# A change to a kernel

A Trainium2 kernel in Tile. Each change is traced through the code before it is run; then its result is given, and at the end why.

## The inputs

From the reference program:

~~~python
kernel_name = 'mk_conv_preact_d2_conv_nchw512_769f76'
~~~

The reference program's inputs, by name, type and shape:

~~~text
x: float32 [2, 512, 64, 64]
L0_conv_dw_w: float32 [512, 1, 3, 3]
L0_conv_dw_b: float32 [512]
L0_conv_ln_g: float32 [512]
L0_conv_ln_b: float32 [512]
L0_conv_off_w: float32 [512, 288]
L0_conv_off_b: float32 [288]
L0_conv_mask_w: float32 [512, 144]
L0_conv_mask_b: float32 [144]
L0_conv_in_w: float32 [512, 512]
L0_conv_in_b: float32 [512]
L0_conv_out_w: float32 [512, 512]
L0_conv_out_b: float32 [512]
L1_conv_Wq: float32 [64, 512]
L1_conv_Wk: float32 [64, 512]
L1_conv_Wv: float32 [512, 512]
L1_conv_align_w: float32 [64]
L1_conv_Wfc: float32 [512, 512]
L1_conv_bfc: float32 [512]
L1_conv_gamma: float32 [512]
L1_conv_beta: float32 [512]
~~~

## The kernel

This version passes the check below. Parts that the changes do not touch are left out, as marked.

~~~python
from collections import deque
from contextlib import ExitStack
from itertools import zip_longest
import concourse.bass as bass
import concourse.tile as tile
from concourse import mybir
from concourse.masks import make_identity
from concourse._compat import with_exitstack
F32 = mybir.dt.float32
I32 = mybir.dt.int32
AF = mybir.ActivationFunctionType
ALU = mybir.AluOpType
# ... lines 13 to 24 left out
G = 16
# ... lines 26 to 39 left out
def general_path(ctx: ExitStack, tc: tile.TileContext, t_in: dict, out: bass.AP):
# ... lines 41 to 78 left out
    with ExitStack() as l0:
# ... lines 80 to 83 left out
        sm = l0.enter_context(tc.tile_pool(name="l0small", bufs=2))
# ... lines 85 to 107 left out
        def build_table(n):
            for kb in range(KB):
                raw = []
                st = sm.tile([P, 8, 6], F32, name="gn_st")
                for h in range(2):
# ... lines 113 to 116 left out
                    raw.append(t)
# ... lines 118 to 236 left out
        urgent, lazy = deque(), deque()
        def step(queue):
            while queue:
                try:
                    next(queue[0])
                    return
                except StopIteration:
                    queue.popleft()
        def drain(queue):
            while queue:
                step(queue)
        lazy.append(build_table(0))
# ... lines 249 to 251 left out
        for n in range(NB):
            for t in range(NT):
# ... lines 254 to 258 left out
                if sub == 1 and ch + 1 < NCH:
                    urgent.append(features(n, ch + 1))
                if t == NT - 6 and n + 1 < NB:
                    drain(urgent)
                    lazy.append(build_table(n + 1))
                if t + 1 < NT:
                    urgent.append(sampling(n, t + 1))
                idx, wt = points.pop((n, t))
                acc = sm.tile([P, G, CG], F32, name="acc")
                for g in range(G):
# ... lines 269 to 279 left out
                    step(urgent)
                    step(lazy)
# ... lines 282 to 305 left out
    with ExitStack() as l1:
# ... lines 307 to 312 left out
        with ExitStack() as at:
            aw = at.enter_context(tc.tile_pool(name="l1w", bufs=1))
            kv = at.enter_context(tc.tile_pool(name="l1kv", bufs=1))
            wk2 = at.enter_context(tc.tile_pool(name="l1work", bufs=2))
            ps = at.enter_context(tc.tile_pool(name="l1ps", bufs=2, space=PSUM))
# ... lines 318 to 337 left out
            for n in range(NB):
# ... lines 339 to 346 left out
                for ch in range(NCH):
# ... lines 348 to 354 left out
                    xs.append(xt)
# ... lines 356 to 394 left out
                for qb in range(NCH):
# ... lines 396 to 436 left out
                    else:
                        last.append(ct)
# ... lines 439 to 467 left out
PR, PC = 4, 8
# ... lines 469 to 472 left out
NW = 25
NSEQ = NB * NCH
# ... lines 475 to 477 left out
LEAD = 4
SCORE_MAX = 6.0
@with_exitstack
def kernel_body(ctx: ExitStack, tc: tile.TileContext, t_in: dict, out: bass.AP):
    nc = tc.nc
    keep = ctx.enter_context(tc.tile_pool(name="keep", bufs=1))
    far = keep.tile([P, NSEQ], F32, name="far")
    sums = keep.tile([P, 2, 4 * G], F32, name="sums")
    nc.vector.memset(sums, 0.0)
# ... lines 487 to 491 left out
    again = window_path(tc, t_in, out, far, sums, al, beyond)
# ... lines 493 to 495 left out
def window_path(
    ctx: ExitStack, tc: tile.TileContext, t_in: dict, out: bass.AP, far: bass.AP, sums: bass.AP, al_max: bass.AP,
    beyond: bass.AP,
):
# ... lines 500 to 507 left out
    q_d = [[dram.tile([DQ, 2, CH], F32, name=f"wq{n}_{k}") for k in range(NCH // 2)] for n in range(NB)]
    v_d = [[dram.tile([7, P, 7, P], F32, name=f"wv{n}_{g}") for g in range(NG)] for n in range(NB)]
# ... lines 510 to 548 left out
    def group_norm(mv, k, small, psum):
        result = []
        for _ in group_norm_steps(mv, k, small, psum, result):
            pass
        return result
    with ExitStack() as l0:
# ... lines 555 to 557 left out
        sm = l0.enter_context(tc.tile_pool(name="w0small", bufs=1))
# ... lines 559 to 591 left out
        wf = [io.tile([P, C], F32, tag="res", name="wf", bufs=4) for _ in range(KB)]
# ... lines 593 to 615 left out
        def image_stats(n):
            mv = sm.tile([P, KB, 2], F32, name="gn_mv")
            room = [early[:, 0], early[:, 1], io.tile([P, CH], F32, name="xraw")] if n else []
            pieces, ahead = deque((kb, h) for kb in range(KB) for h in range(NCH)), deque()
            def refill():
                while len(ahead) < 3 and pieces:
                    k2, h2 = pieces.popleft()
                    ahead.append(room[len(pieces) % 3])
# ... lines 624 to 627 left out
            for kb in range(KB):
                st = sm.tile([P, NCH, 6], F32, name="gn_st")
                for h in range(NCH):
                    if n == 0:
                        t = img[kb][:, h * CH : (h + 1) * CH]
                    else:
                        refill()
                        t = ahead.popleft()
# ... lines 636 to 645 left out
        def project(i):
# ... lines 647 to 650 left out
            raws = deque()
            def read(kb):
                if i < 3:
                    raws.append(img[kb][:, lo * W : hi * W].rearrange("p (r c) -> p r c", c=W))
                else:
                    t = io.tile([P, ROWS + 2, W], F32, name="raw", bufs=3)
                    nc.sync.dma_start(t[:, : hi - lo, :].rearrange("p r c -> p (r c)"), x_v[n, :, kb, lo * W : hi * W])
                    raws.append(t[:, : hi - lo, :])
# ... lines 659 to 665 left out
            for kb in range(KB):
                nc.scalar.activation(
                    xn[:, kb, r0 : r0 + hi - lo, :], raws.popleft(),
# ... lines 669 to 751 left out
        def weights(i):
# ... lines 753 to 786 left out
            nc.vector.tensor_add(sums[:, 0], sums[:, 0], sx)
            nc.vector.tensor_add(sums[:, 1], sums[:, 1], rs)
# ... lines 789 to 806 left out
            at = sm.tile([P, G, 4, 32], F32, tag="tx", name="at")
            for b in range(4):
                part = slice(4 * b, 4 * b + 4)
                nc.scalar.copy(
                    at.rearrange("p g t w -> p w t g")[:, :NW, :, part],
# ... lines 812 to 814 left out
            for b in range(4):
                pt = ps.tile([P, 4, P], F32, tag="mm", name="p_tr")
                for g in range(4):
                    nc.tensor.transpose(pt[:, g, :], at[:, 4 * b + g].rearrange("p t w -> p (t w)"), ident)
# ... lines 819 to 831 left out
        def sample(i):
            n, ch = divmod(i, NCH)
            at = [awT[32 * t : 32 * t + NW].rearrange("w g (c s r p) -> w c r g s p", c=2, s=2, r=PR) for t in range(4)]
            for d0 in range(0, PR * PC, 4):
                pb = ps.tile([P, 4, 2 * PX * G], F32, tag="big", bufs=2, name="pb")
                for k in (0, 2, 1, 3):
                    r, c = divmod(d0 + k, PC)
                    off, t = SEL0 - (r * SX + c), c // 2
                    nc.tensor.matmul(
                        pb[:SN, k, :], sel[32 * t : 32 * t + NW, off : off + SN], at[t][:, c % 2, r], start=True, stop=True
# ... lines 842 to 883 left out
        def run(*generators):
            for gen in generators:
                for _ in gen:
                    pass
        class Chain:
            def __init__(self, stage, i):
                self.steps = stage(i) if 0 <= i < NSEQ else iter(())
            def __call__(self, steps=1):
                for _ in range(steps):
                    next(self.steps, None)
            def rest(self):
                for _ in self.steps:
# ... lines 896 to 952 left out
        def next_to_last(y, v, m, w):
# ... lines 954 to 960 left out
            for _ in range(4):
# ... lines 962 to 970 left out
        def last_period(y, v, m, _):
# ... lines 972 to 978 left out
            for _ in range(8):
                m()
                next(norm, None)
            for _ in norm:
# ... lines 983 to 1005 left out
        later, y, f = image_stats(1), Chain(sample, NSEQ), Chain(features, 2)
        def more():
            next(later, None)
        with tc.manual_schedule():
# ... lines 1010 to 1033 left out
            for _ in range(6):
# ... lines 1035 to 1043 left out
            for _ in range(3):
# ... lines 1045 to 1054 left out
            for _ in range(3):
# ... lines 1056 to 1067 left out
            for i in range(NSEQ):
                if i == NCH - 3:
                    run(later)
# ... lines 1071 to 1083 left out
    with ExitStack() as l1, tc.manual_schedule():
# ... lines 1085 to 1096 left out
        def ring_piece(name):
            taken.append(name)
            return piece(name)
        waiting = deque((n, qb, h) for h in range(2) for n in reversed(range(NB)) for qb in range(NCH))
        ready, free, stored = deque(), deque(), deque()
# ... lines 1102 to 1116 left out
        behind = deque()
        def store(queue):
            n, qb, h, ct = behind.popleft()
            queue.dma_start(out_v[n, :, 2 * h : 2 * h + 2, qb * CH : (qb + 1) * CH], ct)
        def put_out(late=False, queue=nc.scalar):
            n, qb, h, ct, xr = ready.popleft()
# ... lines 1123 to 1128 left out
            while behind:
                store(queue)
            nc.vector.tensor_add(ct, ct, xr)
            if late:
                behind.append((n, qb, h, ct))
            else:
                nc.gpsimd.dma_start(out_v[n, :, 2 * h : 2 * h + 2, qb * CH : (qb + 1) * CH], ct)
            free.append(xr)
            stored.append(ct)
            if len(stored) > 3:
                free.append(stored.popleft())
        def refill(queue):
            while waiting and len(free) > 1:
                fetch(lambda name: free.popleft(), queue)
        def fetch(new, queue):
            n, qb, h = waiting.popleft()
            xr = new("xr")
            queue.dma_start(xr, x1_d[n][qb][:, 2 * h : 2 * h + 2, :])
            ct = None
            if n + 1 < NB or qb < NCH - 2:
                ct = new("cr")
                queue.dma_start(ct, c_d[n][qb][:, 2 * h : 2 * h + 2, :])
            ready.append((n, qb, h, ct, xr))
        with ExitStack() as inner:
            wk = inner.enter_context(tc.tile_pool(name="w1work", bufs=1))
            ps = inner.enter_context(tc.tile_pool(name="w1ps", bufs=1, space=PSUM))
            def bank(name):
                return ps.tile([P, 4, HQ], F32, tag="A", name=name, bufs=4)
            def pair_bank(name):
                return bank(name).rearrange("p (a s) q -> p a (s q)", a=2)
            class Bank:
                def tile(self, shape, dtype, tag, name):
                    return pair_bank(name)[:, 0, :]
            ones = bnp.tile([P, P], F32, name="ones_k")
            nc.vector.memset(ones, 1.0)
            def normalize(t, k0, sc, bi):
                for r in range(2):
                    k = k0 + r
                    nc.scalar.activation(
                        t[:, r, :], t[:, r, :], AF.Identity, bias=bi[:, k : k + 1], scale=sc[:, k : k + 1]
                    )
            def load_chunk(n, ch, queue, name="xt"):
                halves = [piece(name) for _ in range(2)]
                for h in range(2):
                    queue.dma_start(halves[h], x1_d[n][ch][:, 2 * h : 2 * h + 2, :])
                return halves
            def load_pixels(n, i, queue):
                return [load_chunk(n, 2 * i + h, queue) for h in range(2)]
            def sum_pixels(engine, pair):
                (a_lo, a_hi), (b_lo, b_hi) = pair
                s = [piece("xs") for _ in range(4)]
                engine.tensor_add(s[0], b_lo, b_hi)
                engine.tensor_sub(s[1], s[0], a_lo)
                engine.tensor_sub(s[2], a_lo, b_lo)
                engine.tensor_sub(s[3], a_hi, s[1])
                return s
            def value_output(queue):
                t = [piece("wc") for _ in range(2)]
                for j in range(2):
                    queue.dma_start(t[j], wc_d[:, 2 * j : 2 * j + 2, :])
                return t
            def sum_value_output(wc):
                b = [x.rearrange("p r (l c) -> p l r c", l=2) for x in wc]
                t = [piece("wcs", (P, 2, 2, HC)) for _ in range(2)]
                nc.vector.tensor_sub(t[0][:, 0], b[0][:, 1], b[0][:, 0])
                nc.vector.tensor_sub(t[0][:, 1], b[1][:, 1], t[0][:, 0])
                nc.vector.tensor_sub(t[1][:, 0], b[1][:, 1], b[0][:, 1])
                nc.vector.tensor_sub(t[1][:, 1], t[0][:, 1], b[1][:, 0])
                return t
            def filling(even, odd, store, room=None):
                def finish(x, at, k):
                    if room:
                        o = room("vsum", (P, 2, 3, P))[:, :k]
                    else:
                        o = wk.tile([P, 2, 3, P], F32, tag="tt", name="vsum", bufs=LEAD + 1)[:, :k]
                    nc.vector.tensor_sub(o[:, :, 0, :], x[:, :, 0, :], x[:, :, 1, :])
                    nc.vector.tensor_add(
                        o[:, :, 1:3, :], o[:, :, 0, :].unsqueeze(2).to_broadcast([P, k, 2, P]), x[:, :, 2:4, :]
                    )
                    to = store[at : at + k].rearrange("j p b m -> p j b m")
                    nc.sync.dma_start(to[:, :, 0:4, :], x)
                    nc.sync.dma_start(to[:, :, 4:7, :], o)
# ... lines 1211 to 1224 stand in the diff
                nc.vector.tensor_sub(odd, odd, mid.to_broadcast([P, 2, 4, P]))
                yield
                finish(odd, 5, 2)
            def key_tile():
                return lent.tile([P, NCH // 2, CH], F32, tag="keys", name="keys")
            def query_tile():
                return lent.tile([P, 2, CH], F32, tag="q", name="q")
            keys = key_tile()
            def load_queries(n, k):
                q = query_tile()
                for h in range(2):
                    nc.gpsimd.dma_start(q[h * DQ : (h + 1) * DQ], q_d[n][k])
                return q
            class Chunk:
                def __init__(self, n, k):
                    self.n, self.k = n, k
# ... lines 1241 to 1246 stand in the diff
            PLACE = (0, 2, 4, 1, 5, 3, 6)
            rin = wk.tile([P, 2, CH], F32, name="rin")
            def blocks(t):
                return t.rearrange("p a (s q) -> p (a s) q", s=2)
            def transform(t):
                x = blocks(t)
                nc.vector.tensor_sub(x[:, 1], x[:, 1], x[:, 0])
            def produce(c, key, g):
                h, qh = ROW[key]
                for k in (g, g + 1):
                    i, u = divmod(k, 2)
                    p = pair_bank("pS")
                    for a in range(2):
                        r = slice(a * DQ, (a + 1) * DQ)
                        nc.tensor.matmul(
                            p[:, a, :], keys[r, i, (2 * u + h) * P : (2 * u + h + 1) * P], c.q[r, qh, :],
                            start=True, stop=True,
                        )
                    e = piece("e")
                    nc.scalar.activation(e.rearrange("p a q -> p (a q)"), p.rearrange("p a q -> p (a q)"), AF.Exp)
                    c.e[key, k] = e
            def add_total(c, qh, t, direct=False):
                parts = c.tot.setdefault(qh, [])
                if len(parts) == 2:
                    if direct:
                        nc.vector.tensor_add(parts[0], parts[0], t)
                    else:
                        nc.gpsimd.dma_start(parts[0], t, accum_op=ALU.add)
                        parts.reverse()
                else:
                    parts.append(piece("tot"))
                    nc.gpsimd.dma_start(parts[-1], t)
            def second_row(c, g):
                t0, t1 = c.e["e0", g], c.e["e1", g]
                nc.vector.tensor_sub(t0, t1, t0)
                nc.vector.tensor_add(t1, t1, c.e["e3", g])
                if g < NG:
                    add_total(c, 1, t1, g + 2 >= NG)
            def settle(c, key, g, direct=False):
                for k in (g, g + 1):
# ... lines 1287 to 1293 stand in the diff
                t, u = c.tot[qh]
                nc.vector.tensor_add(t, t, u)
            def total(c, qh):
                t = c.tot[qh][0]
                nc.vector.tensor_add(t[:, 1, :], t[:, 1, :], t[:, 0, :])
                nc.vector.tensor_add(t[:, 1, HQ:], t[:, 1, HQ:], t[:, 0, :HQ])
            def spread_total(c, qh):
                p = pair_bank("pr")[:, 0, :]
                nc.tensor.matmul(p, ones, c.tot.pop(qh)[0][:, 1, :], start=True, stop=True)
                scale_residual(c, qh, p)
                nc.scalar.copy(rin[:, qh, :], p)
            def load_residual(c, qh):
                x = load_chunk(c.n, 2 * c.k + qh, nc.gpsimd, "xq")
                for h in range(2):
                    c.e[f"e{2 * h + qh}", NG] = x[h]
            def norm_residual(c, qh):
                for h in range(2):
                    normalize(c.e[f"e{2 * h + qh}", NG], 2 * h, *norms[c.n])
            def scale_residual(c, qh, p):
                for h in range(2):
                    t = c.e[f"e{2 * h + qh}", NG]
                    nc.vector.tensor_mul(t, t, p.unsqueeze(1).to_broadcast([P, 2, CH]))
                    transform(t)
                if qh:
                    second_row(c, NG)
            def inner_sums(c, p, g):
                x = blocks(c.e[c.order[p][0], g])
                t = wk.tile([P, 3, HQ], F32, name="tt", bufs=LEAD + 1)
                nc.vector.tensor_sub(t[:, 0], x[:, 1], x[:, 3])
                nc.vector.tensor_add(t[:, 1:3], t[:, 0].unsqueeze(1).to_broadcast([P, 2, HQ]), x[:, 0:3:2])
                return t
            def load_values(c, p, g, queue):
                n, j = c.n, PLACE[c.order[p][1]]
                t = wk.tile([P, 7, P], F32, name="v", bufs=4)
                k = 4 if plain(c, p) else 7
                queue.dma_start(t[:, :k], (v_d[n][g][j] if g < NG else w_d[j])[:, :k])
                return t
            def plain(c, p):
                return c.end and p >= 5
            def fourth_block(v):
                nc.vector.tensor_sub(v[:, 4], v[:, 1], v[:, 3])
            def plain_products(c, p, g, v):
                ax, ay = c.acc
                x = blocks(c.e[c.order[p][0], g])
                for out, blk, op, first, final in (
                    (ax[:, 0], 0, x[:, 0], True, False), (ax[:, 1], 2, x[:, 2], False, True),
                    (ax[:, 2], 0, x[:, 1], True, False), (ax[:, 2], 2, x[:, 3], False, True),
                    (ay[:, 1], 3, x[:, 2], True, False), (ay[:, 2], 3, x[:, 3], True, False),
                    (ay[:, 0], 4, x[:, 0], False, True), (ay[:, 2], 4, x[:, 1], False, True),
                ):
                    nc.tensor.matmul(out, v[:, blk, :], op, start=(first and g == 0), stop=(final and g == NG))
            def products(c, p, g, v, t):
                if g == 0:
                    c.acc = bank("accx"), bank("accy")
                if plain(c, p):
                    plain_products(c, p, g, v)
                    return
                ax, ay = c.acc
                x = blocks(c.e[c.order[p][0], g])
                for out, blk, op, first, final in (
                    (ax[:, 0], 0, x[:, 0], True, False), (ax[:, 1], 2, x[:, 2], False, True),
                    (ax[:, 2], 4, t[:, 0], True, True),
                    (ay[:, 0], 3, t[:, 2], True, False), (ay[:, 1], 1, x[:, 1], False, True),
                    (ay[:, 2], 5, x[:, 3], True, False), (ay[:, 3], 6, t[:, 1], False, True),
                ):
                    nc.tensor.matmul(out, v[:, blk, :], op, start=(first and g == 0), stop=(final and g == NG))
            def first_copy(c):
                ax, ay = c.acc
                u = wk.tile([P, HQ], F32, name="u")
                nc.scalar.copy(u, ax[:, 0])
                return u
            def last_half(c, t, ch, qh, r):
                cb = 2 * ch + r
                nc.vector.tensor_mul(t[:, r, :], t[:, r, :], rin[:, qh, :])
                nc.scalar.activation(t[:, r, :], t[:, r, :], AF.Identity, bias=bfc[:, cb : cb + 1])
            def last_stats(c, t, ch, qh):
                kept[2 * c.k + qh, ch] = t
                for r in range(2):
                    nc.vector.bn_stats(bst[:, 2 * ch + r, c.n * NCH + 2 * c.k + qh, :], t[:, r, :])
            def finish(c, t, ch, qh):
                if not c.end:
                    nc.vector.tensor_mul(t, t, rin[:, qh, :].unsqueeze(1).to_broadcast([P, 2, CH]))
                for r in range(2):
                    cb = 2 * ch + r
                    if c.end:
                        nc.vector.tensor_mul(t[:, r, :], t[:, r, :], rin[:, qh, :])
                    nc.scalar.activation(t[:, r, :], t[:, r, :], AF.Identity, bias=bfc[:, cb : cb + 1])
                qb = 2 * c.k + qh
                if c.n + 1 == NB and c.k + 1 == NCH // 2:
                    kept[qb, ch] = t
                else:
                    nc.scalar.dma_start(c_d[c.n][qb][:, 2 * ch : 2 * ch + 2, :], t)
                yield
                for r in range(2):
                    nc.vector.bn_stats(bst[:, 2 * ch + r, c.n * NCH + qb, :], t[:, r, :])
            def collect(c, p, u, acc):
                ax, ay = acc
                m, form = c.m, c.order[p][1]
                if plain(c, p):
# ... lines 1393 to 1407 left out
                    else:
# ... lines 1409 to 1412 left out
                        yield from finish(c, most, 1, 1)
# ... lines 1414 to 1417 left out
                nc.vector.tensor_add(y[:, 0:2], u.unsqueeze(1).to_broadcast(bc), ax[:, 1:3])
                nc.vector.tensor_add(y[:, 2:4], y[:, 1].unsqueeze(1).to_broadcast(bc), ay[:, 0:2])
                nc.vector.tensor_add(y[:, 1], y[:, 3], ay[:, 2])
                nc.vector.tensor_sub(y[:, 2:4], y[:, 2:4], ay[:, 3].unsqueeze(1).to_broadcast(bc))
                yield
                if form == 0:
                    m["all"] = t
                elif form == 1:
                    nc.vector.tensor_add(t, t, m["all"])
                    for _ in range(7):
                        yield
                    yield from finish(c, t, 0, 0)
                elif form == 4:
                    nc.vector.tensor_add(t, t, m["all"])
                    m["high"] = t
                    if c.end:
                        m["low"] = m["all"]
                    m.pop("all")
                elif form == 2:
                    nc.vector.tensor_add(m["low"], m["low"], t)
                    nc.vector.tensor_add(m["high"], m["high"], t)
                elif form == 3:
                    high = m.pop("high")
                    nc.vector.tensor_add(high, high, t)
                    if c.end:
                        yield from finish(c, high, 0, 1)
                        nc.vector.tensor_add(t, t, m["low"])
                        m["most"] = t
                    else:
                        nc.vector.tensor_add(t, t, m["low"])
                        yield
                        for _ in zip_longest(finish(c, high, 0, 1), finish(c, t, 1, 1)):
                            yield
                elif form == 6:
                    if c.end:
                        most = m.pop("most")
                        nc.vector.tensor_add(most, most, t)
                        nc.vector.tensor_add(m["low"], m["low"], t)
                        yield
                        yield from finish(c, most, 1, 1)
                    else:
                        nc.vector.tensor_add(t, t, m["all"])
                        m["low"] = t
                else:
                    nc.vector.tensor_add(t, t, m.pop("low"))
                    yield
                    yield from finish(c, t, 1, 0)
            EVENTS = {}
            for key, slots in (
                ("e0", (-16, -14, -12, -10)), ("e2", (-7, -5, -3, -1)), ("e3", (2, 4, 6, 8)), ("e1", (11, 13, 15, 20))
            ):
                for k, l in enumerate(slots):
                    EVENTS.setdefault(l, []).append((key, 2 * k))
            class Attention:
                def __init__(self, n):
                    self.n = n
                    self.chunks = [Chunk(n, k) for k in range(NCH // 2)]
                    self.v, self.t, self.open, self.ends = {}, {}, [], []
                def before(self, l, c):
                    for done in self.open:
                        settle(*done)
                    self.open = []
                    for key, g in EVENTS.get(l, ()):
                        produce(c, key, g)
                        self.open.append((c, key, g))
                def sums(self, s):
                    if s < NCH // 2 * SLOTS:
                        k, l = divmod(s, SLOTS)
                        p, g = divmod(l, NG + 1)
                        self.t[s] = None if plain(self.chunks[k], p) else inner_sums(self.chunks[k], p, g)
                def fetch(self, s):
                    if s < NCH // 2 * SLOTS:
                        k, l = divmod(s, SLOTS)
                        self.v[s] = load_values(
                            self.chunks[k], *divmod(l, NG + 1), nc.scalar if s < 6 else nc.sync
                        )
                def at(self, l, c, s):
                    if l in (-7, 17):
# ... lines 1496 to 1503 stand in the diff
                        self.sums(s + 2)
                    up, down = l - (22 if c.end else 30), l - (28 if c.end else 40)
                    if 0 <= up <= NG:
                        nc.vector.tensor_add(c.e["e3", up], c.e["e0", up], c.e["e3", up])
                    if 0 <= down <= NG:
                        nc.vector.tensor_sub(c.e["e2", down], c.e["e2", down], c.e["e3", down])
                def slot(self, s):
                    k, l = divmod(s, SLOTS)
                    c = self.chunks[k]
                    nxt = self.chunks[k + 1] if k + 1 < NCH // 2 else None
                    self.fetch(s + 3)
                    if l % (NG + 1) == 0 and self.ends:
                        next(self.ends[-1], None)
                    if l == 20:
                        merge(c, 1)
                    self.before(l, c)
                    if nxt and l >= 43:
                        if l == 43:
                            nxt.q = load_queries(self.n, k + 1)
                        self.before(l - SLOTS, nxt)
                        self.at(l - SLOTS, nxt, s)
                    self.at(l, c, s)
                    if l == 21:
                        total(c, 1)
# ... lines 1528 to 1534 stand in the diff
                    if l + 1 < SLOTS and plain(c, (l + 1) // (NG + 1)):
                        fourth_block(self.v[s + 1])
                    products(c, p, g, self.v.pop(s), self.t.pop(s))
                    for e in self.ends[:-1] if g == 0 else self.ends:
                        next(e, None)
                    if g == NG:
                        self.ends = self.ends[-1:] + [
                            collect(c, p, None if plain(c, p) else first_copy(c), c.acc)
                        ]
                def rest(self):
                    for e in self.ends:
                        for _ in e:
                            pass
            def check(l):
                if l == 8:
                    nc.vector.tensor_reduce(over[:, 0:1], far, AX.X, ALU.max)
                    nc.vector.tensor_scalar(over[:, 0:1], over[:, 0:1], 0.0, 2.0, ALU.is_gt, ALU.mult)
                    nc.vector.tensor_reduce(over[:, 1:2], sums, AX.XY, ALU.max)
                    nc.vector.tensor_scalar(over[:, 1:2], over[:, 1:2], SUM_MAX, 2.0, ALU.is_gt, ALU.mult)
                    nc.vector.tensor_max(over[:, 0:1], over[:, 0:1], over[:, 1:2])
                if l == 11:
                    p = pair_bank("p_over")[:, 0, :]
                    nc.tensor.transpose(p[0:1, 0:P], over[:, 0:1], ident)
                    nc.tensor.matmul(p[0:1, P : P + 1], al_max[:, 1:2], al_max[:, 0:1], start=True, stop=True)
                    flag.append(p)
                if l == 12:
                    p = flag.pop()
                    most = over[0:1, 2:3]
                    nc.vector.tensor_reduce(most, p[0:1, 0 : P + 1], AX.X, ALU.max)
                    nc.vector.tensor_scalar(beyond, most, 1.0, None, ALU.is_gt)
            def values(t, pair, s, wc, wcs, x, between):
                cols = slice(t * P, (t + 1) * P)
                (a_lo, a_hi), (b_lo, b_hi) = pair
                bx, by = bank("pvx"), bank("pvy")
                def product(out, a, b):
                    for r in range(2):
                        nc.tensor.matmul(out, a[:, r, cols], b[:, r, :], start=(r == 0), stop=(r == 1))
                product(bx[:, 0], a_lo, wc[0][:, :, :HC])
                product(bx[:, 1], a_hi, wc[1][:, :, :HC])
                product(bx[:, 2], s[1], wcs[0][:, 1])
                u = piece("u", (P, 4, HQ))
                nc.scalar.copy(u[:, 0], bx[:, 0])
                product(by[:, 1], s[2], wcs[1][:, 0])
                product(by[:, 2], s[0], wcs[0][:, 0])
                product(by[:, 0], s[3], wc[1][:, :, HC:])
                product(by[:, 3], b_hi, wcs[1][:, 1])
                va, vb = [x[:, j].rearrange("p (k c) m -> p k (c m)", k=2) for j in range(2)]
                bc = [P, 2, HQ]
                nc.vector.tensor_add(va[:, 0], u[:, 0], bx[:, 1])
                nc.vector.tensor_add(u[:, 1], u[:, 0], bx[:, 2])
                between(1)
                nc.vector.tensor_add(u[:, 2:4], u[:, 1].unsqueeze(1).to_broadcast(bc), by[:, 1:3])
                nc.vector.tensor_add(vb, u[:, 3].unsqueeze(1).to_broadcast(bc), by[:, 0:2])
                nc.vector.tensor_sub(va[:, 1], u[:, 2], by[:, 3])
                between(2)
            pixels = {i: [[piece("xt") for _ in range(2)] for _ in range(2)] for i in range(2)}
            def fill_pixels(i, h, r, queue):
                queue.dma_start(pixels[i][h][r], x1_d[0][2 * i + h][:, 2 * r : 2 * r + 2, :])
            fill_pixels(0, 0, 0, nc.gpsimd)
            for h in range(2):
                for r in range(2):
                    fill_pixels(1, h, r, nc.sync)
            for h, r in ((0, 1), (1, 0), (1, 1)):
                fill_pixels(0, h, r, nc.gpsimd)
            wc = value_output(nc.gpsimd)
            weights = [piece("wform", (P, 2, 4, P)) for _ in range(2)]
            for h in range(2):
                for j in range(2):
                    nc.sync.dma_start(
                        weights[h][:, j].rearrange("p (r c) m -> p r (c m)", r=2),
                        t_in["wfcT"].rearrange("(h r p) m -> h p r m", p=P, r=2)[h][:, :, j * HC : (j + 1) * HC],
                    )
            def second_norm():
                mv = bnp.tile([P, KB, 2], F32, name="mv2")
                for k in range(KB):
                    nc.vector.bn_aggr(mv[:, k, :], stats2[1][:, k, :, :].rearrange("p a b -> p (a b)"))
                yield
                yield from group_norm_steps(mv, KB, bnp, Bank(), norms[1])
            norms = [norm0, []]
            later = second_norm()
            for x in pixels[0]:
                for h in range(2):
                    normalize(x[h], 2 * h, *norms[0])
            psums = {0: sum_pixels(nc.vector, pixels[0])}
            wcs = sum_value_output(wc)
            fill = deque([filling(*weights, w_d)])
            def step(count):
                while fill and count:
                    if next(fill[0], 0) == 0:
                        fill.popleft()
                    else:
                        count -= 1
            EARLY = {
                (1, 1): ("e0", 0), (1, 3): ("e0", 2), (2, 1): ("e0", 4), (2, 3): ("e2", 0),
                (3, 0): ("e0", 6), (3, 1): ("e2", 2), (3, 2): ("e2", 4), (3, 3): ("e2", 6),
            }
            for n in range(NB):
                at = Attention(n)
                first = at.chunks[0]
                for i in range(NCH // 2):
                    if 0 < i < 3 or n and i == 0:
                        k = i + 1 if i else 1
                        pixels[k] = load_pixels(n, k, nc.gpsimd)
                    pk = pair_bank("pk")
                    for h in range(2):
                        for kb in range(KB):
                            nc.tensor.matmul(
                                pk[:, h, :], wkq[:, kb, h : h + 2].rearrange("p h d -> p (h d)"),
                                pixels[i][h][kb // 2][:, kb % 2, :], start=(kb == 0), stop=(kb == KB - 1),
                            )
                    qt = piece("qt", (P, CH))
                    for h in range(2):
                        rk, rq = slice(h * DQ, (h + 1) * DQ), slice((1 - h) * DQ, (2 - h) * DQ)
                        nc.scalar.activation(qt[rq], pk[rq, h, :], AF.Tanh)
                        nc.scalar.activation(keys[rk, i, :], pk[rk, h, :], AF.Tanh)
                    nc.scalar.activation(qt, qt, AF.Identity, scale=al)
                    for h in range(2):
                        nc.scalar.dma_start(q_d[n][i][:, h, :], qt[(1 - h) * DQ : (2 - h) * DQ, :])
                    if i == 0:
                        first.q = load_queries(n, 0)
                    if i:
                        psums[i] = sum_pixels(nc.vector, pixels[i])
                    for t in range(4):
                        if t % 2 == 0:
# ... lines 1659 to 1664 stand in the diff
                                    settle(*done)
                                produce(first, *event)
                                at.open = [(first, *event, i == 3)]
                            step(2)
                        values(t, pixels[i], psums[i], wc, wcs, raw[-1], between)
                        if t in (1, 2) and i + 1 < NCH // 2:
                            for h in range(2):
                                normalize(pixels[i + 1][t - 1][h], 2 * h, *norms[n])
                        if t % 2:
                            g = 2 * i + t // 2
                            fill.append(filling(*raw, v_d[n][g], piece if g + 1 == NG else None))
                        if i == 3 and t == 2:
                            for s in range(3):
# ... lines 1678 to 1693 stand in the diff
                    if n + 1 < NB:
                        if l == 47:
                            pixels[0] = load_pixels(n + 1, 0, nc.gpsimd)
                        if l == 49:
                            wc = value_output(nc.sync)
                        if l == 51:
                            wcs = sum_value_output(wc)
                        if l in (52, 53):
                            for h in range(2):
                                normalize(pixels[0][l - 52][h], 2 * h, *norms[n + 1])
                        if l == 55:
                            psums[0] = sum_pixels(nc.vector, pixels[0])
                    if n + 1 == NB:
                        check(l)
                    if n + 1 == NB and l >= 22:
                        if l == 47:
                            for _ in batch_norm(0):
                                pass
                        if l > 47:
                            put_out(True, nc.scalar if l < SLOTS - 3 else nc.sync)
                        if l == 57:
                            put_out(True)
                        if l > 49:
                            refill(nc.gpsimd)
                        if l == 22:
                            room = key_tile()
                            spare = deque((room[:, 0:2], room[:, 2:4]))
                        live = 3 + sum(last + g >= l for last in (28, 36, 45, 54) for g in range(NG + 1))
                        if waiting and (spare or live + len(taken) + 2 <= 37):
                            fetch(lambda name: spare.popleft() if spare else ring_piece(name), nc.gpsimd)
                if n + 1 == NB:
                    while waiting and len(taken) + 2 <= 34:
                        fetch(ring_piece, nc.sync)
                    for _ in at.ends.pop():
                        pass
                    refill(nc.sync)
                    for _ in batch_norm(1):
                        pass
                at.rest()
        fin = l1.enter_context(tc.tile_pool(name="w1fin", bufs=8, reuse_waits="tile"))
        for _ in range(min(4, len(waiting))):
            fetch(lambda name: fin.tile([P, 2, CH], F32, tag="f", name=name), nc.sync)
        while ready:
            if len(ready) == 1:
                flag.append(nc.values_load(beyond[0:1, 0:1], min_val=0, max_val=1,
                                           skip_runtime_bounds_check_because="a comparison's result"))
            put_out()
            refill(nc.sync)
        return flag.pop()
def _arrays(inputs):
    import numpy as np
    a = {k: np.asarray(v) for k, v in inputs.items()}
    d = {k: a[k] for k in ("x", "L0_conv_in_w", "L0_conv_in_b", "L0_conv_out_w", "L1_conv_Wv")}
    for k in ("L0_conv_dw_b", "L0_conv_ln_g", "L0_conv_ln_b", "L0_conv_out_b",
              "L1_conv_bfc", "L1_conv_gamma", "L1_conv_beta"):
        d[k] = a[k].reshape(KB, P).T
    d["L0_conv_dw_w"] = a["L0_conv_dw_w"].reshape(KB, P, 9).transpose(1, 0, 2)
    ow = a["L0_conv_off_w"].reshape(C, GP, 2)
    ob = a["L0_conv_off_b"].reshape(GP, 2)
    d["om_w"] = np.concatenate([ow[:, :, 0], ow[:, :, 1], a["L0_conv_mask_w"]], 1)
    d["om_b"] = np.concatenate([ob[:, 0], ob[:, 1], a["L0_conv_mask_b"]])
    d["wqT"], d["wkT"], d["wfcT"] = (a[f"L1_conv_{k}"].T for k in ("Wq", "Wk", "Wfc"))
    d["L1_conv_align_w"] = a["L1_conv_align_w"].reshape(DQ, 1)
    pix, pt = np.arange(P)[:, None], np.arange(GP)[None, :]
    d["grid"] = np.concatenate([pix % W + pt % NP // 3, pix // W + pt % NP % 3], 1)
    d["gidx"] = np.broadcast_to(pt // NP, (P, GP))
    pos = np.arange(NQ)[None, :, None] * P + pix[:, :, None] + np.array(CORNERS)[None, None, :]
    row, col = pos // WP, pos % WP
    d["maskq"] = ((row >= 1) & (row <= H) & (col >= 1) & (col <= W)).reshape(P, NQ * 4)
    d["gmat"] = (pix // 16 == np.arange(P)[None, :] // 16) / 16.0
    for k in ("grid", "gidx", "maskq", "gmat"):
        d[k] = d[k].astype(np.float32)
    return {k: np.ascontiguousarray(v) for k, v in d.items()}
def kernel(**inputs):
    import concourse.bacc as _bacc
    from concourse.bass_utils import run_bass_kernel_spmd as _run
    nc = _bacc.Bacc("TRN2", target_bir_lowering=False, num_devices=1)
    arrays, aps = {}, {}
# ... lines 1772 to 1779 left out
~~~

## The check

Each version is built for the chip and then run in the instruction-level simulator with its race detector on. The run must end, and the outputs must be finite and agree with the reference within bounds. A version can fail by a data race, a semaphore race, a deadlock, NaN or inf, wrong values, a read of memory that it has not written, or a refusal by the build. The simulator fills memory that was never written with NaN and refuses most reads of bytes that still belong to an earlier tile. Tile gives a tile its slot at its first write; tiles of one tag take their slots in the order in which the code first writes them, while other ready work may be reordered; a deadlock over slots is found when the kernel is built.

## Change 1, to the kernel above

~~~diff
--- before.py
+++ after.py
@@ -1211,14 +1211,14 @@
                 for x in (even, odd):
                     nc.vector.tensor_add(x[:, :, 1, :], x[:, :, 1, :], x[:, :, 3, :])
                 yield
+                nc.vector.tensor_sub(even[:, 1], even[:, 1], odd[:, 1])
+                yield
+                finish(even, 0, 2)
+                yield
                 finish(odd, 2, 2)
-                yield
-                nc.vector.tensor_sub(even[:, 1], even[:, 1], odd[:, 1])
                 yield
                 mid = piece("vform", (P, 2, 4, P))[:, :1]
                 nc.vector.tensor_sub(mid[:, 0], even[:, 0], even[:, 1])
-                yield
-                finish(even, 0, 2)
                 yield
                 finish(mid, 4, 1)
                 yield
@@ -1241,6 +1241,7 @@
                     self.end = n + 1 == NB and k + 1 == NCH // 2
                     self.order = END if self.end else ORDER
                     self.e, self.tot, self.m, self.q = {}, {}, {}, None
+                    self.later = deque()
             ROW = {"e0": (0, 0), "e1": (0, 1), "e2": (1, 0), "e3": (1, 1)}
             ORDER = (("e0", 0), ("e2", 1), ("e1", 6), ("e3", 4), ("e3", 2), ("e0", 3), ("e2", 5))
             END = (("e0", 0), ("e2", 1), ("e3", 4), ("e3", 2), ("e0", 3), ("e1", 6), ("e2", 5))
@@ -1287,7 +1288,10 @@
                     e = c.e[key, k]
                     transform(e)
                     if key in ("e0", "e2"):
-                        add_total(c, 0, e, direct)
+                        if direct and key == "e2":
+                            c.later.append(e)
+                        else:
+                            add_total(c, 0, e, direct)
                     if key == "e1":
                         second_row(c, k)
             def merge(c, qh):
@@ -1496,8 +1500,8 @@
                         load_residual(c, int(l > 0))
                     if l in (-3, 20):
                         norm_residual(c, int(l > 0))
-                    if l in (5, 23):
-                        spread_total(c, int(l > 5))
+                    if l in (5 if c.k else 6, 23):
+                        spread_total(c, int(l > 6))
                     if l in (9, 33):
                         nc.vector.reciprocal(rin[:, int(l > 9), :], rin[:, int(l > 9), :])
                     if l in (6, 24):
@@ -1528,7 +1532,11 @@
                         self.sums(s + 3)
                     if l + LEAD not in (8, 24, 26):
                         self.sums(s + LEAD)
+                    for _ in range(min(len(c.later), 2 if s else 0)):
+                        add_total(c, 0, c.later.popleft(), True)
                     if l == 4:
+                        while c.later:
+                            add_total(c, 0, c.later.popleft(), True)
                         merge(c, 0)
                         total(c, 0)
                     p, g = divmod(l, NG + 1)
@@ -1659,6 +1667,9 @@
                             raw = []
                         raw.append(piece("vform", (P, 2, 4, P)))
                         def between(stage):
+                            if (i, t, stage) == (3, 3, 2):
+                                at.sums(0)
+                                at.sums(1)
                             event = EARLY.get((i, t))
                             if event and stage == 2:
                                 for done in at.open:
@@ -1678,16 +1689,16 @@
                                 at.fetch(s)
                     pixels.pop(i)
                     psums.pop(i)
-                for s in range(LEAD):
+                for s in range(2, LEAD):
                     at.sums(s)
                 for s in range(NCH // 2 * SLOTS):
                     if s == 0:
                         at.at(-7, first, s)
-                    if s == 2:
+                    if s == 3:
                         at.at(-3, first, s)
                     at.slot(s)
-                    if s < 5:
-                        step(2)
+                    if s in (0, 1, 2, 8, 9, 10, 11):
+                        step(1)
                     if n == 0 and s in (92, 94, 96, 98, 101, 103):
                         next(later, None)
                     l = s - (NCH // 2 - 1) * SLOTS
~~~

### Trace

1. The hunks, in the diff's order.
 - `filling`: `even[:, 1] -= odd[:, 1]` and `finish(even, 0, 2)` move ahead of `finish(odd, 2, 2)`. This touches tag "tt" or pieces, and rows of the DRAM tiles `v_d` and `w_d`.
 - `Chunk`: a new deque `later`.
 - `settle`: direct "e2" tiles go into `c.later` instead of into `add_total`.
 - `at`: `spread_total` for half 0 of chunk 0 moves from l=5 to l=6.
 - `slot`: up to two `later` adds per slot, and the remainder at l=4 before `merge`.
 - `between`: `at.sums(0)` and `at.sums(1)` run at (3, 3, 2), and the later loop starts at 2.
 - Slot loop: `at.at(-3)` moves from s=2 to s=3. `step(2)` for s<5 becomes `step(1)` for s in (0, 1, 2, 8, 9, 10, 11).

2. `filling`, data order: does the reorder change a stored value? The old code ran add, `finish(odd,2,2)`, then `even[:,1] -= odd[:,1]`. `finish` only reads x, so odd is unchanged when even subtracts it. The new `finish(even)` still follows that subtraction, `mid` still reads the updated even, and `odd -= mid` still follows `finish(odd,2,2)`. All stored values match.

3. `filling`, number of yields. The new body is: adds, y1; even sub, y2; `finish(even,0,2)`, y3; `finish(odd,2,2)`, y4; mid, y5; `finish(mid,4,1)`, y6; `odd -= mid`, y7; `finish(odd, 5, 2)`, end. That is seven yields and eight segments, the same as before. Running the eighth segment takes an eighth `next`.

4. `later`: are all totals added before use? EARLY gives e2 groups 0, 2, 4, 6 at (2,3), (3,1), (3,2), (3,3). The opening tuple is `(first, *event, i == 3)`, so group 0 has direct False and goes through the old path. Groups 2 and 4 are settled at (3,2) and (3,3), giving four entries. Group 6 is settled by `self.before` in slot 0, giving two more. Slot 0 pops `min(6, 0)` = 0, and slots 1, 2 and 3 pop two each, which empties the deque. `while c.later` at l=4 covers any rest before `merge(c, 0)`. Each e2 tile was transformed before it was queued, and the `down` subtraction that rewrites e2 starts at l=40 (28 for the end chunk). For later chunks `self.open.append((c, key, g))` leaves direct at its default False, so nothing is queued there. `tot[0]` already has two parts: e0 0 and e0 1 made them, and the direct branch adds into `parts[0]`.

5. `at.sums(0)` and `at.sums(1)` early: do they read finished tiles? They read `c.e["e0", 0]` and `c.e["e0", 1]`, produced at (1,1) and transformed when (1,3) settles `at.open`. Both precede (3,3,2). The two "tt" tiles take two of LEAD + 1 = 5 slots. Group 6's filling then takes one more for its last `finish`, which is released by its stores. The g=7 filling passes `piece` as room and takes no "tt" slot. Sums 2 and 3 then make four live tiles, as before. No cycle shows.

6. `spread_total` at l=6 with `at.at(-3)` at s=3. `load_residual` for half 0 comes from `at.at(-7)` at s=0, normalization at s=3, `total(c, 0)` at l=4, the product at l=6, and the reciprocal of `rin` at l=9. The order holds. What `if l in (6, 24):` runs is left out, so nothing is claimed about it.

7. Slot loop: do seven single steps finish the g=7 filling? First, which fillings remain when slots start? `between` calls `step(2)` unconditionally, at stages 1 and 2, which is four counts per t. In `step`, a yield returns None, and `None == 0` is false, so it costs one count. Exhaustion returns 0, pops the generator and costs none. The weights filling gets 4 + 4 at i=0, t=0 and 1: seven yields, and the eighth `next` runs the last segment and pops. Group 0 is appended after t=1 and gets t=2 and 3 in the same way. A middle case, g=3, is appended at i=1, t=3 and is done by i=2, t=1. Group 6 is appended at i=3, t=1 and ends in the last `step(2)` of i=3, t=3.

8. Group 7 is appended after that call, so its first `next` comes in the slot loop.
 - Old: s=0 to 3 give eight tries, and the eighth runs `finish(odd, 5, 2)`.
 - New: s=0 adds; s=1 even sub; s=2 rows 0 and 1; s=8 rows 2 and 3; s=9 mid; s=10 row 4; s=11 `odd -= mid`, stopping at y7.

 No eighth call follows in this image's slot loop. The next `step` is in `between` of the following image, and for n=1 there is none.

9. Who reads rows 5 and 6 of `v_d[0][7]`? `load_values` uses `j = PLACE[c.order[p][1]]` with PLACE = (0, 2, 4, 1, 5, 3, 6). ORDER[2] is ("e1", 6), hence j=6, and ORDER[3] is ("e3", 4), hence j=5. With NG + 1 = 9 slots per p, p=2, g=7 is slot 25. `self.fetch(s + 3)` issues its load at s=22: `v_d[0][7][6]`. The only store to that row is `finish(odd, 5, 2)` through `store[5:7]`, which has not been issued at s=22. Row 5 follows at s=31 for slot 34. Could another line write them? The only `filling` call on `v_d` is the one that was stopped, and the slot loop has no drain.

10. The other g=7 rows are in time. Row 0 is loaded at s=4 for slot 7, and its store was issued after slot 2. Row 2 is loaded at s=13 for slot 16, and its store came after slot 8. Only the last pair is missed. Tile can order a load after an earlier traced write, but here the write is traced after the load, or never for n=1, so no wait can help.

11. Weighing. Steps 2 to 6 raise no fault on the printed lines. Steps 8 and 9 give a fault certain on every schedule: the load at s=22 fetches row 6 of a DRAM tile in which only rows 0 to 4 have been stored. Those bytes were never written, so the fill is NaN, and `products` would carry it into the accumulators for both images. The unwritten read is met first, with NaN as its consequence. The forecast is a failure as a read of never-written memory; appearing instead as NaN is the nearest alternative.

Verdict before the run: it reads memory that it has not written, or goes out of bounds (chance of passing: 4 in 100).

### Result

The version produced NaN or inf.

~~~text
NonfiniteError: wv0_7_91 has 114688 nan elements, 100%
~~~

## Trying a fix

Step 9 already found this fault. The message's `wv0_7_91` is `v_d[0][7]`, and its 114688 elements are 128 x 7 x 128, one whole row. That is the size of the seven-block load of row 6. The repair must supply the missing eighth `next` before s=22.

~~~diff
--- before.py
+++ after.py
@@ -1698,5 +1698,5 @@
                         at.at(-3, first, s)
                     at.slot(s)
-                    if s in (0, 1, 2, 8, 9, 10, 11):
+                    if s in (0, 1, 2, 8, 9, 10, 11, 12):
                         step(1)
                     if n == 0 and s in (92, 94, 96, 98, 101, 103):
~~~

At s=12 the eighth `next` runs `finish(odd, 5, 2)`, so rows 5 and 6 are stored before the loads at s=22 and s=31, in both images; exhaustion then empties `fill`. The odd piece lives until s=12 and its "vsum" piece comes late, but about 30 pieces are live there, fewer than near l=20. The piece count is left out, so a slot deadlock stays a small risk, as does a hidden fault in the other hunks. Chance of passing: 88 in 100.

The patched version passed the check.

The run confirms that the eighth `next` at s=12 ends the NaN read, and the build finds no deadlock over the piece slots, whose number is set in left-out lines; the patched version was not run on a chip. The patch cures the fault: the rows are now stored before their loads. It gives up nothing of the change, since the seven earlier calls keep their slots. Adding s=3 to the tuple instead would also give eight calls. The other hunks passed together, so none is proven alone.

## Why change 1 failed

A generator's last segment runs only on the `next` after its last yield, and in straight code the dependencies that Tile itself adds make a load wait only for a write traced before it. Before the change, `step(2)` for `s < 5` offered ten counts, more than group 7's filling needs, and its last store was traced at s=3.

The code settles the chip: the failing version would load bytes that no store of the kernel had yet filled, in image 1 never, so its results would be wrong (not run).

The trace in hindsight. The forecast of a failure was right; the kind in its verdict was not. Steps 8 and 9 decided it and hold. The run reports that read as NaN in the loaded data, the alternative which step 11 named. The patched version keeps the edits of steps 2 to 6 and passes, which closes those for the simulator only. Step 6 is wrong that the body of `if l in (6, 24):` is left out: it is `self.sums(s + 2)`, printed directly after the lines that stand in the diff. At l=6 it follows `spread_total` in `at` and reads the scaled e0 tile of slot 8, so the order holds there too.

To carry over. When the calls that advance a generator are rescheduled, count its segments, one more than its yields, against the calls made before the first reader of what the last segment stores.
